# A change to a kernel

A Trainium2 kernel in raw Bass for eight cores. Each change is traced through the code before it is run; then its result is given, and at the end why.

## The inputs

From the reference program:

~~~python
kernel_name = 'mk_lm_tower_d1_tok_ids512_r4_b547d7'
~~~

The reference program's inputs, by name, type and shape, before any split over the cores:

~~~text
x: int32 [32, 512]
L0_tok_emb_weight: float32 [125, 128]
L0_tok_conv_weight: float32 [128, 1, 2]
L0_attn_attention_weights: float32 [128, 128]
L0_ffn_Ins_tk: float32 [1, 16, 128]
L0_ffn_gate_w: float32 [128, 8]
L0_ffn_expert_w: float32 [8, 128, 128]
L0_ffn_expert_b: float32 [8, 128]
L0_ffn_gamma_w: float32 [8, 128]
L0_ffn_beta_w: float32 [8, 128, 128]
L0_ffn_rmod_w: float32 [128, 8]
~~~

## The kernel

This version passes the check below. Parts that the changes do not touch are left out, as marked.

~~~python
import concourse.bass as bass
from concourse import mybir
from contextlib import ExitStack
def tower_kernel(
    nc: bass.Bass,
    tokens: bass.AP,
    emb_weight: bass.AP,
    conv_weight: bass.AP,
    attn_weight: bass.AP,
    instructions: bass.AP,
    gate_weight: bass.AP,
    expert_weight: bass.AP,
# ... lines 13 to 17 left out
):
# ... lines 19 to 23 left out
    AX = mybir.AxisListType
    B, S = tokens.shape
    V, D = emb_weight.shape
    E = gate_weight.shape[1]
    NI = instructions.shape[1]
    P = 128
    J = S // P
# ... lines 31 to 45 left out
    with ctx:
# ... lines 47 to 63 left out
        gate_w = sb("gate_w", [P, E], fp32)
        gate_hi = sb("gate_hi", [P, E], fp16)
        gate_lo = sb("gate_lo", [P, E], fp16)
# ... lines 67 to 70 left out
        expert_b = sb("expert_b", [E, D], fp32)
        beta_w = sb("beta_w", [P, E, D], fp32)
# ... lines 73 to 77 left out
        mean_of = sb("mean_of", [P, E * (P + 1)], fp32)
        own_column = sb("own_column", [E, P], fp32)
        gam_of = sb("gam_of", [E, P], fp32)
# ... lines 81 to 84 left out
        bias_row = sb("bias_row", [P, D], fp32)
# ... lines 86 to 96 left out
        weight_top = sb("weight_top", [P, 3], fp32)
        bias_max = sb("bias_max", [P, 1], fp32)
        bias_top = sb("bias_top", [P, 1], fp32)
# ... lines 100 to 103 left out
        inv_step = sb("inv_step", [P, 5], fp32)
# ... lines 105 to 113 left out
        ident = sb("ident", [P, P], fp32)
        centre = sb("centre", [P, P], fp32)
# ... lines 116 to 171 left out
        ps_y = [bank(f"ps_y{n}") for n in range(2)]
        ps_o = [bank(f"ps_o{n}") for n in range(2)]
# ... lines 174 to 176 left out
        ps_embed = [ps_a, ps_o[0], ps_o[1], ps_b]
        ps_tokens = [ps_y[0], ps_y[1], ps_y[0], ps_y[1]]
# ... lines 179 to 185 left out
        loaded = {n: sem(f"loaded_{n}") for n in ("emb", "conv", "attn", "gate", "expert", "bias", "beta", "small")}
# ... lines 187 to 192 left out
        consts_made = sem("consts_made")
        pool_setup = sem("pool_setup")
        dve_setup = sem("dve_setup")
        ident16_made = sem("ident16_made")
        sixteenth_made = sem("sixteenth_made")
        rows_cleared = sem("rows_cleared")
        rows_made = sem("rows_made")
# ... lines 200 to 215 left out
        means_out = sem("means_out")
        mean_cleared = sem("mean_cleared")
        mean_masked = sem("mean_masked")
        gam_ready = sem("gam_ready")
        scales_ready = sem("scales_ready")
        centre_made = sem("centre_made")
        gate_mm = sem("gate_mm")
        expert_mm = sem("expert_mm")
        expert_hi_done = sem("expert_hi_done")
# ... lines 225 to 230 left out
        gate_ready = sem("gate_ready")
        experts_ready = sem("experts_ready")
        gam_y_ready = sem("gam_y_ready")
        bias_scaled = sem("bias_scaled")
# ... lines 235 to 238 left out
        h_relu = sem("h_relu")
# ... lines 240 to 249 left out
        phi_done = sem("phi_done")
# ... lines 251 to 253 left out
        exp_done = sem("exp_done")
# ... lines 255 to 264 left out
        h2lo_done = sem("h2lo_done")
# ... lines 266 to 288 left out
        def y_slot(b, j):
            i = b * J + j
            first = SPARE_FROM * J
            if i < first:
                return ps_y, i - 1
            if i % 2:
                return ps_s, (i - 2 if i - 2 > first else None)
            return ps_y, (i - 2 if i - 2 >= first else first - 1)
        block = ctx.enter_context(nc.Block())
        @block.sync
        def _(sp):
            sp.dma_start(emb[0:112, :], emb_weight[0:112, :]).then_inc(loaded["emb"], 16)
            sp.dma_start(emb[112:V, :], emb_weight[112:V, :]).then_inc(loaded["emb"], 16)
            sp.dma_start(attn_w[:, :], attn_weight).then_inc(loaded["attn"], 16)
            sp.dma_start(gate_w[:, :], gate_weight).then_inc(loaded["gate"], 16)
            sp.dma_start(ins_w[:, :], instructions[0, :, :]).then_inc(loaded["small"], 16)
            sp.dma_start(gamma_w[:, :], gamma_weight).then_inc(loaded["small"], 16)
            sp.dma_start(rmod_w[:, :], rmod_weight).then_inc(loaded["small"], 16)
            sp.dma_start(expert_b[:, :], expert_bias).then_inc(loaded["bias"], 16)
            sp.dma_start(expert_w[:, :, :], expert_weight.rearrange("e l d -> l e d")).then_inc(loaded["expert"], 16)
            sp.dma_start(beta_w[:, :, :], beta_weight.rearrange("e h d -> h e d")).then_inc(loaded["beta"], 16)
            for b in range(B - 1):
                for pair in range(J // 2):
                    sp.wait_ge(finished[b][pair], 2)
                sp.dma_start(out_rows[b, :, :, :], out_sb[b][:, :, :]).then_inc(out_stored, 16)
            for half in range(2):
                js = slice(half * J // 2, (half + 1) * J // 2)
                sp.wait_ge(finished[B - 1][half], 2)
                sp.dma_start(out_rows[B - 1, :, js, :], out_sb[B - 1][:, js, :]).then_inc(out_stored, 16)
            sp.wait_ge(out_stored, 16 * (B + 1))
        @block.tensor
        def _(pe):
            def keep_warm(bank, count):
# ... lines 322 to 331 stand in the diff
                pe.wait_ge(one_made, 1)
                pe.wait_ge(loaded["conv"], 16)
                for k in range(2):
                    last = nc.tensor.transpose(ps_o[0][:, k:k + 1], conv[:, k:2 * D:2], one[:, :])
                last.then_inc(conv_mm, 1)
            def spread_conv_max():
                pe.wait_ge(ident_made, 1)
                pe.wait_ge(conv_max_found, 1)
                nc.tensor.transpose(ps_s[0][:, 0:P], conv_max[:, :].to_broadcast([P, P]), ident[:, :])\
                  .then_inc(conv_max_mm, 1)
            def spread_emb_max():
                pe.wait_ge(emb_max_found, 1)
                nc.tensor.transpose(ps_o[1][:, 0:V], emb_max[0:V, :].to_broadcast([V, P]), ident[0:V, 0:V])\
                  .then_inc(emb_max_mm, 1)
            def spread_taps():
                pe.wait_ge(taps_split, 1)
                for part, columns in enumerate((taps_hi, taps_lo)):
                    for k in range(2):
                        at = (2 * part + k) * D
                        last = nc.tensor.matmul(ps_s[1][0:V, at:at + D], columns[:, k:k + 1].to_broadcast([P, V]),
                                                ident16[:, :], start=True, stop=True)
                last.then_inc(taps_mm, 1)
            def spread_attn_max():
                pe.wait_ge(taps_split, 1)
                pe.wait_ge(attn_max_found, 1)
# ... lines 357 to 366 stand in the diff
                pe.wait_ge(onehot_ready[2], 1)
                pe.wait_ge(onehot_ready[3], 1)
                pe.wait_ge(sixteenth_made, 1)
                pe.wait_ge(loaded["small"], 48)
                nc.tensor.matmul(ps_y[0][:, 0:P], ins_w[:, :], sixteenth[:, :], start=True, stop=True)\
                  .then_inc(means_mm, 1)
                nc.tensor.transpose(ps_y[1][:, 0:E], gamma_w[:, :], ident[0:E, 0:E]).then_inc(means_mm, 1)
            def mean_products():
                pe.wait_ge(means_out, 2)
                nc.tensor.matmul(ps_y[1][:, 0:E], ins_mean[:, :], rmod_w[:, :], start=True, stop=True)
                nc.tensor.matmul(ps_y[1][:, E:2 * E], ins_mean[:, :], gamma_t[:, :], start=True, stop=True)
                nc.tensor.matmul(ps_y[1][0:E, P:2 * P], gamma_t[:, :], ins_mean[:, :], start=True, stop=True)\
# ... lines 379 to 394 stand in the diff
            def bias_products():
# ... lines 396 to 410 stand in the diff
                if b == 0:
                    pe.wait_ge(table_ready, 1)
                for part in range(2):
                    if b == 0 and part == 1:
                        pe.wait_ge(table_ready, 2)
                    for j in range(J):
                        for tap in range(2):
                            toks = onehot[b][0:V, tap + j:tap + j + J * (P - 1) + 1:J]
                            last = nc.tensor.matmul(ps_embed[b][:, j * D:(j + 1) * D], toks,
                                                    (table_hi, table_lo)[part][0:V, tap, :],
                                                    start=(part == 0 and j == 0 and tap == 0),
                                                    stop=(part == 1 and j == J - 1 and tap == 1))
                last.then_inc(h_mm, 1)
            def turn_u1(b):
                if b == 0:
                    pe.wait_ge(h_relu, 2)
                else:
                    pe.wait_ge(plo_done, b)
                for j in range(J):
                    pe.wait_ge(u1_done[b], j + 1)
                    last = nc.tensor.transpose(ps_a[:, j * P:(j + 1) * P], u1[b][:, j, 0:D], ident[:, :])
                last.then_inc(t_mm, 1)
            def project(b):
                if b == 0:
                    pe.wait_ge(attn_ready, 1)
                pe.wait_ge(utlo_done, b + 1)
                for n, (w, u) in enumerate(((attn_hi, uT_hi), (attn_hi, uT_lo), (attn_lo, uT_hi))):
                    last = nc.tensor.matmul(ps_a[:, :], w[:, :], u[b][:, :], start=(n == 0), stop=(n == 2))
                last.then_inc(p_mm, 1)
            def scores(b, t):
# ... lines 441 to 458 stand in the diff
                for t in range(J):
                    last = nc.tensor.matmul(o, probs[b % 2][:, t, s * P:(s + 1) * P], u1[b][:, t, 0:D + 1],
                                            start=(t == 0), stop=(t == J - 1))
                last.then_inc(o_mm, 1)
            def turn_h2(b, half):
                if half == 0:
                    if b == 0:
                        pe.wait_ge(h_relu, 2 * B)
                    elif b < B - 1:
                        pe.wait_ge(acc_init, b)
                    else:
                        pe.wait_ge(plo_done, B)
                pe.wait_ge(h2_done, b * 2 + half + 1)
                for j in range(half * J // 2, (half + 1) * J // 2):
                    last = nc.tensor.transpose(ps_ffn[b][:, j * P:(j + 1) * P], h2[b][:, j, :], ident[:, :])
                last.then_inc(h2_mm, 1)
            def gate(b):
                if b == 0:
                    pe.wait_ge(gate_ready, 1)
                pe.wait_ge(h2lo_done, b + 1)
                for j in range(J):
                    rows = slice(j * P, (j + 1) * P)
                    for n, (h, w) in enumerate(((h2T_hi, gate_hi), (h2T_hi, gate_lo), (h2T_lo, gate_hi))):
                        last = nc.tensor.matmul(ps_ffn[b][:, j * E:(j + 1) * E], h[b][:, rows], w[:, :],
# ... lines 483 to 489 stand in the diff
            def bias_rows(b):
                if b == 0:
                    pe.wait_ge(bias_ready, 1)
                pe.wait_ge(ct_done, b + 1)
                nc.tensor.matmul(ps_ffn[b][:, :], cT[b][:, :], bias_blocks[:, :, :], start=True, stop=True)\
                  .then_inc(b_mm, 1)
            def experts(b, j, half):
# ... lines 497 to 503 stand in the diff
                elif before >= 0:
                    if half:
                        pe.wait_ge(y_odd_done, before + 1)
                    else:
                        pe.wait_ge(acc_step[before % 2], (before // 2 + 1) * HE)
                rows = slice(j * P, (j + 1) * P)
                es = slice(half * HE, (half + 1) * HE)
                for n, (h, w) in enumerate(((h2T_hi, expert_hi), (h2T_hi, expert_lo), (h2T_lo, expert_hi))):
                    last = nc.tensor.matmul(banks[half][:, :], h[b][:, rows], w[:, es, :],
                                            start=(n == 0), stop=(n == 2))
                last.then_inc(y_odd_mm if half else y_even_mm, 1)
            pe.wait_ge(warm_made, 1)
# ... lines 516 to 518 left out
            spread_conv_max()
            keep_warm(ps_b, 1)
            spread_rows(0)
            spread_emb_max()
            spread_rows(1)
            keep_warm(ps_b, 1)
            spread_taps()
            keep_warm(ps_b, 4)
            embed(0)
            spread_attn_max()
            spread_rows(2)
            embed(1)
            spread_rows(3)
# ... lines 532 to 538 stand in the diff
            turn_u1(1)
            instruction_means()
# ... lines 541 to 563 stand in the diff
            experts(0, 0, 0)
            turn_u1(3)
            scores(2, 0)
            experts(0, 0, 1)
            attend(1, 0)
            attend(1, 1)
            attend(1, 2)
            turn_combine(0)
            attend(1, 3)
            bias_rows(0)
            scores(2, 1)
            project(3)
            turn_h2(1, 0)
# ... lines 577 to 635 left out
        def _(act):
            act.dma_start(conv[:, :], conv_weight.rearrange("d o k -> o (d k)")).then_inc(loaded["conv"], 16)
# ... lines 638 to 640 left out
            def one_hot_on_scalar(b):
                act.wait_ge(tokens_made, 1)
                act.wait_ge(rows_mm, b + 1)
                nc.scalar.activation(off[b][0:V, :], ps_y[b % 2][0:V, :], ACT.Abs, bias=minus_id[0:V, 0:1])\
# ... lines 645 to 648 left out
            def attn_out():
                act.wait_ge(loaded["attn"], 16)
                act.wait_ge(attn_scaled, 1)
                nc.scalar.activation(attn_hi[:, :], attn_w[:, :], ACT.Copy, scale=inv_step[:, 0:1])\
                  .then_inc(attn_hi_done, 1)
            def means_copy():
                act.wait_ge(means_mm, 1)
                nc.scalar.activation(ins_mean[:, :], ps_y[0][:, 0:P], ACT.Copy).then_inc(means_out, 1)
                act.wait_ge(means_mm, 2)
                nc.scalar.activation(gamma_t[:, :], ps_y[1][:, 0:E], ACT.Copy).then_inc(means_out, 1)
            def experts_hi(half):
                act.wait_ge(scales_ready, 1)
                act.wait_ge(expert_mm, half + 1)
                es = slice(half * HE, (half + 1) * HE)
                centred = ps_y[half][:, :].rearrange("p (e d) -> p e d", e=HE)
                nc.scalar.activation(expert_hi[:, es, :], centred, ACT.Copy, scale=inv_step[:, 2:3])
                nc.scalar.activation(expert_lifted[:, es, :], centred, ACT.Copy, scale=inv_step[:, 2:3])\
                  .then_inc(expert_hi_done, 1)
            def relu(b):
# ... lines 668 to 671 left out
                for half in range(halves):
                    js = slice(half * J // halves, (half + 1) * J // halves)
                    nc.scalar.activation(h1[b][:, js, :],
                                         ps_embed[b][:, :].rearrange("p (j d) -> p j d", j=J)[:, js, :], ACT.Relu,
                                         scale=h_scale[:, 0:1]).then_inc(h_relu, 2 // halves)
# ... lines 677 to 684 left out
            def p_hi(b):
                act.wait_ge(p_mm, b + 1)
                nc.scalar.activation(pT_hi[b][:, :], ps_a[:, :], ACT.Copy, scale=PROJ_SCALE).then_inc(phi_done, 1)
            def tanh(b, t):
                i = b * J + t
                act.wait_ge(s_mm, i + 1)
                if i >= 4:
                    act.wait_ge(exp_done, i // 2 - 1)
                nc.scalar.activation(th[t // 2][:, t % 2, :], ps_s[t % 2][:, :], ACT.Tanh, scale=unscale[:, 0:1])\
                  .then_inc(tanh_done, 1)
            def exp(b, pair):
# ... lines 696 to 698 left out
                nc.scalar.activation(probs[b % 2][:, 2 * pair:2 * pair + 2, :], th[pair][:, :, :], ACT.Exp)\
                  .then_inc(exp_done, 1)
# ... lines 701 to 710 left out
            def y_out(b, j):
                i = b * J + j
                if j == 0:
                    act.wait_ge(pick_step, b * PICK + PICK_Y)
                act.wait_ge(y_odd_mm, i + 1)
                if i >= 8:
                    act.wait_ge(halves_done, i - 7)
                for n in range(HE):
                    y = y_slot(b, j)[0][1][:, n * D:(n + 1) * D]
                    last = nc.scalar.activation(y_odd[i // 2 % 4][:, i % 2, n, :], y, ACT.Copy,
                                                scale=combine_y[b][:, j, HE + n:HE + n + 1])
                last.then_inc(y_odd_done, 1)
            one_hot_on_scalar(0)
            one_hot_on_scalar(1)
            relu(0)
            attn_out()
            relu(1)
            u1_hi(0)
            relu(2)
            p_hi(0)
            relu(3)
            tanh(0, 0)
            tanh(0, 1)
            norm_1(1)
            u1_hi(1)
            tanh(0, 2)
            tanh(0, 3)
            means_copy()
            exp(0, 0)
            p_hi(1)
            exp(0, 1)
            norm_1(2)
            experts_hi(0)
            u1_hi(2)
            norm_1(3)
            tanh(1, 0)
            experts_hi(1)
            tanh(1, 1)
            h2_hi(0)
            p_hi(2)
            exp(1, 0)
            tanh(1, 2)
            tanh(1, 3)
            gate_exp(0)
# ... lines 755 to 796 left out
        def _(dve):
            count = [0]
            def link(ins):
                count[0] += 1
                ins.then_inc(dve_setup, 1)
                dve.wait_ge(dve_setup, count[0])
            def powers(cols):
                link(nc.vector.tensor_scalar(step_of[:, cols].bitcast(i32), step_of[:, cols].bitcast(i32),
                                             EXPONENT_BITS, None, ALU.bitwise_and))
                link(nc.vector.reciprocal(inv_step[:, cols], step_of[:, cols]))
            def measure_emb():
                dve.wait_ge(loaded["emb"], 32)
                nc.vector.tensor_reduce(emb_max[0:V, :], emb[0:V, :], AX.X, ALU.max, apply_absolute_value=True)\
                  .then_inc(emb_max_found, 1)
            def measure_conv():
                dve.wait_ge(conv_mm, 1)
                nc.vector.tensor_reduce(conv_max[:, :], ps_o[0][:, 0:2], AX.X, ALU.max, apply_absolute_value=True)\
                  .then_inc(conv_max_found, 1)
            def quant_conv():
                dve.wait_ge(conv_max_mm, 1)
                link(nc.vector.tensor_reduce(quant_top[:, 1:2], ps_s[0][:, 0:P], AX.X, ALU.max))
                link(nc.vector.tensor_scalar(quant_step[:, 1:2], quant_top[:, 1:2], 1.0 / QMAX, None, ALU.mult))
                link(nc.vector.reciprocal(quant_inv[:, 1:2], quant_step[:, 1:2]))
            def quant_emb():
                dve.wait_ge(emb_max_mm, 1)
                link(nc.vector.tensor_reduce(quant_top[:, 0:1], ps_o[1][:, 0:V], AX.X, ALU.max))
                link(nc.vector.tensor_scalar(quant_step[:, 0:1], quant_top[:, 0:1], 1.0 / QMAX, None, ALU.mult))
                link(nc.vector.reciprocal(quant_inv[:, 0:1], quant_step[:, 0:1]))
            def split_taps():
                nc.vector.tensor_scalar(taps_coarse[:, :], ps_o[0][:, 0:2], quant_inv[:, 1:2], COARSE * ROUND,
                                        ALU.mult, ALU.add)
                link(nc.vector.tensor_scalar(taps_round[:, :], ps_o[0][:, 0:2], quant_inv[:, 1:2], ROUND,
                                             ALU.mult, ALU.add))
                link(nc.vector.tensor_scalar(taps_hi[:, :], taps_coarse[:, :], COARSE * ROUND, None, ALU.subtract))
                nc.vector.scalar_tensor_tensor(taps_lo[:, :], taps_round[:, :], ROUND, taps_hi[:, :],
                                               ALU.subtract, ALU.subtract).then_inc(taps_split, 1)
            def quantize_emb():
                link(nc.vector.tensor_scalar(emb_q[0:V, :], emb[0:V, :], quant_inv[0:V, 0:1], ROUND,
# ... lines 835 to 838 left out
            def make_table():
                dve.wait_ge(taps_mm, 1)
                rows = emb_q[0:V, :].unsqueeze(1).to_broadcast([V, 2, D])
# ... lines 842 to 845 left out
            def measure_attn():
                dve.wait_ge(loaded["attn"], 16)
                nc.vector.tensor_reduce(weight_max[:, 0:1], attn_w[:, :], AX.X, ALU.max, apply_absolute_value=True)\
                  .then_inc(attn_max_found, 1)
            def measure_gate():
                dve.wait_ge(loaded["gate"], 16)
                nc.vector.tensor_reduce(weight_max[:, 1:2], gate_w[:, :], AX.X, ALU.max, apply_absolute_value=True)\
                  .then_inc(weight_max_found, 1)
            def measure_experts():
                dve.wait_ge(loaded["expert"], 16)
                nc.vector.tensor_reduce(weight_max[:, 2:3], expert_w[:, :, :], AX.XY, ALU.max,
                                        apply_absolute_value=True).then_inc(weight_max_found, 1)
            def scale_attn():
                dve.wait_ge(attn_max_mm, 1)
                link(nc.vector.tensor_reduce(weight_top[:, 0:1], ps_s[0][:, 0:P], AX.X, ALU.max))
                link(nc.vector.tensor_scalar(step_of[:, 0:1], weight_top[:, 0:1], 1.0 / LIFT, TINY,
                                             ALU.mult, ALU.max))
                powers(slice(0, 1))
                nc.vector.tensor_scalar(unscale[:, 0:1], step_of[:, 0:1], 1.0 / (LIFT * LIFT * PROJ_SCALE),
                                        None, ALU.mult).then_inc(attn_scaled, 1)
            def make_scales():
                dve.wait_ge(h_scaled, 1)
# ... lines 868 to 874 stand in the diff
                powers(slice(1, 4))
                nc.vector.tensor_scalar(unscale[:, 1:3], step_of[:, 1:3], step_of[:, 3:4], LIFT / H_LIFT,
                                        ALU.mult, ALU.mult)
                nc.vector.tensor_scalar(unscale[:, 3:4], inv_step[:, 3:4], H_LIFT / LIFT, None, ALU.mult)\
                  .then_inc(scales_ready, 1)
            def split_attn():
                dve.wait_ge(attn_hi_done, 1)
                nc.vector.scalar_tensor_tensor(attn_lo[:, :], attn_w[:, :], inv_step[:, 0:1], attn_hi[:, :],
                                               ALU.mult, ALU.subtract).then_inc(attn_ready, 1)
# ... lines 884 to 891 stand in the diff
                dve.wait_ge(consts_made, 1)
                nc.vector.tensor_copy(router_gamma[:, :], ps_y[1][:, 0:E])
                link(nc.vector.tensor_copy(gam[:, :], ps_y[1][:, E:2 * E]))
                nc.vector.tensor_tensor(gam_of[:, :], ps_y[1][0:E, P:2 * P], own_column[:, :], ALU.mult)\
                  .then_inc(gam_ready, 1)
            def scale_gam():
                dve.wait_ge(scales_ready, 1)
                dve.wait_ge(gam_ready, 1)
                nc.vector.tensor_scalar(gam_y[:, :], gam[:, :], unscale[:, 2:3], None, ALU.mult)\
# ... lines 901 to 914 stand in the diff
                  .then_inc(bias_scaled, 1)
            def one_hot(b):
                dve.wait_ge(tokens_made, 1)
                dve.wait_ge(rows_mm, b + 1)
                nc.vector.tensor_scalar(onehot[b][0:V, 1:S + 1], ps_y[b % 2][0:V, :], vocab_id[0:V, 0:1], None,
                                        ALU.is_equal).then_inc(onehot_ready[b], 1)
            def stats_1(b):
                for j in range(J):
                    if b == 0 and j % (J // 2) == 0:
                        dve.wait_ge(h_relu, 1 + 2 * j // J)
                    elif j == 0:
                        dve.wait_ge(h_relu, 2 * b + 2)
                    last = nc.vector.bn_stats(stats1[b][:, j, :], h1[b][:, j, :])
                last.then_inc(st1_done, 1)
            def aggregate_1(b):
                dve.wait_ge(st1_done, b + 1)
                nc.vector.memset(idle[:, b:b + 1], 0.0)
                for j in range(J):
                    last = nc.vector.bn_aggr(mv1[b][:, j, :], stats1[b][:, j, :])
                last.then_inc(mv1_done, 1)
# ... lines 935 to 937 left out
            def shift_1(b):
                dve.wait_ge(rstd1_done, b + 1)
                nc.vector.scalar_tensor_tensor(shift1[b][:, :], mv1[b][:, :, 0], -1.0, rstd1[b][:, :],
                                               ALU.mult, ALU.mult).then_inc(shift1_done[b], 1)
# ... lines 942 to 950 left out
            def p_lo(b):
                dve.wait_ge(phi_done, b + 1)
                nc.vector.scalar_tensor_tensor(pT_lo[b][:, :], ps_a[:, :], PROJ_SCALE, pT_hi[b][:, :],
                                               ALU.mult, ALU.subtract).then_inc(plo_done, 1)
            def invert_sums(b, half):
                dve.wait_ge(o_mm, b * J + half * 2 + 2)
                nc.vector.reciprocal(inv_z[b][:, half, :], ps_o[half][:, D::O_STEP]).then_inc(invz_done, 1)
            def residual(b, half):
                dve.wait_ge(invz_done, b * 2 + half + 1)
                for n in range(2):
                    last = nc.vector.scalar_tensor_tensor(
                        h2[b][:, 2 * half + n, :], ps_o[half][:, n * O_STEP:n * O_STEP + D], inv_z[b][:, half, n:n + 1],
                        h1[b][:, 2 * half + n, :], ALU.mult, ALU.add)
                last.then_inc(h2_done, 1)
            def stats_2(b):
                dve.wait_ge(h2_done, b * 2 + 2)
                for j in range(J):
                    last = nc.vector.bn_stats(stats2[b][:, j, :], h2[b][:, j, :])
                last.then_inc(st2_done, 1)
            def aggregate_2(b):
                dve.wait_ge(st2_done, b + 1)
                nc.vector.memset(idle[:, B + b:B + b + 1], 0.0)
                for j in range(J):
                    last = nc.vector.bn_aggr(mv2[b][:, j, :], stats2[b][:, j, :])
                last.then_inc(mv2_done, 1)
            def h2_lo(b):
                dve.wait_ge(h2hi_done, b + 1)
                nc.vector.scalar_tensor_tensor(h2T_lo[b][:, :], ps_ffn[b][:, :], unscale[:, 3:4], h2T_hi[b][:, :],
                                               ALU.mult, ALU.subtract).then_inc(h2lo_done, 1)
            def routing(b, n):
                def over(x):
                    return x.unsqueeze(2).to_broadcast([P, J, E])
                def every_tile(x):
                    return x.unsqueeze(1).to_broadcast([P, J, E])
                if n > 1 and n != 5:
                    dve.wait_ge(route, b * ROUTE + n - 1)
                if n == 1:
                    dve.wait_ge(g_mm, b + 1)
                    dve.wait_ge(gate_scaled, b + 1)
                    ins = nc.vector.tensor_tensor(routed("gated", b),
                                                  ps_ffn[b][:, 0:J * E].rearrange("p (j e) -> p j e", j=J),
                                                  over(gate_scale[b][:, :]), ALU.mult)
                elif n == 2:
                    ins = nc.vector.tensor_tensor(routed("logits", b), routed("gated", b), every_tile(router_gamma[:, :]),
                                                  ALU.add)
                elif n == 3:
                    ins = nc.vector.tensor_reduce(top1[b][:, :], routed("logits", b), AX.X, ALU.max)
                elif n == 4:
                    ins = nc.vector.tensor_tensor(below[b][:, :, :], routed("logits", b), over(top1[b][:, :]),
                                                  ALU.subtract)
                elif n == 5:
                    ins = nc.vector.tensor_tensor(routed("below", b), routed("logits", b), over(top1[b][:, :]),
                                                  ALU.subtract)
                elif n == 6:
                    ins = nc.vector.scalar_tensor_tensor(routed("rank1", b), routed("below", b), 0.0,
                                                         first_wins[:, :, :], ALU.is_equal, ALU.mult)
                elif n == 7:
                    ins = nc.vector.tensor_reduce(best1[b][:, :], routed("rank1", b), AX.X, ALU.max)
                elif n == 8:
                    ins = nc.vector.tensor_tensor(pick1[b][:, :, :], routed("rank1", b), over(best1[b][:, :]),
                                                  ALU.is_equal)
                elif n == 9:
                    ins = nc.vector.scalar_tensor_tensor(routed("rest", b), pick1[b][:, :, :], MASKED,
                                                         routed("below", b), ALU.mult, ALU.add)
                elif n == 10:
                    ins = nc.vector.tensor_reduce(top2[b][:, :], routed("rest", b), AX.X, ALU.max)
                elif n == 11:
                    ins = nc.vector.tensor_tensor(routed("tied2", b), routed("rest", b), over(top2[b][:, :]),
                                                  ALU.is_equal)
                elif n == 12:
                    ins = nc.vector.tensor_tensor(routed("rank2", b), routed("tied2", b), first_wins[:, :, :], ALU.mult)
                elif n == 13:
                    ins = nc.vector.tensor_reduce(best2[b][:, :], routed("rank2", b), AX.X, ALU.max)
                else:
                    ins = nc.vector.tensor_tensor(routed("pick2", b), routed("rank2", b), over(best2[b][:, :]),
                                                  ALU.is_equal)
                ins.then_inc(route, 1)
            def softmax_sum(b):
                dve.wait_ge(gexp_done, b + 1)
                nc.vector.tensor_reduce(expo_sum[b][:, :], expo[b][:, :, :], AX.X, ALU.add).then_inc(zsum_done, 1)
# ... lines 1031 to 1033 left out
            def combine_weights(b, n):
                if n > 1:
                    dve.wait_ge(pick_step, b * PICK + n - 1)
                if n == 1:
                    dve.wait_ge(route, (b + 1) * ROUTE)
                    ins = nc.vector.tensor_tensor(routed("picks", b), pick1[b][:, :, :], routed("pick2", b), ALU.add)
                elif n == 2:
                    dve.wait_ge(prob_step, (b + 1) * PROB)
                    ins = nc.vector.tensor_tensor(combine_y[b][:, :, :], routed("picks", b), prob_y[b][:, :, :],
                                                  ALU.mult)
                elif n == 3:
                    ins = nc.vector.tensor_tensor(
                        cpack[b][:, :, :].rearrange("p j (h e) -> p j h e", h=2)[:, :, :, 0:E],
                        routed("picks", b).unsqueeze(2).to_broadcast([P, J, 2, E]),
                        prob_lift[b][:, :, :].unsqueeze(2).to_broadcast([P, J, 2, E]), ALU.mult)
                elif n == 4:
                    ins = nc.vector.tensor_tensor(routed("combine", b), routed("picks", b), prob_lift[b][:, :, :],
                                                  ALU.mult)
                else:
                    ins = nc.vector.tensor_tensor(cpack[b][:, :, E:2 * E], routed("combine", b), cpack[b][:, :, 0:E],
# ... lines 1054 to 1081 left out
            nc.vector.memset(mean_of[:, :], 0.0).then_inc(mean_cleared, 1)
# ... lines 1083 to 1086 left out
            quant_emb()
            quantize_emb()
            make_table()
            make_h_scale()
            measure_attn()
            scale_attn()
            stats_1(0)
            aggregate_1(0)
            split_attn()
            one_hot(2)
            one_hot(3)
            norm_1_on_vector(0)
            stats_1(1)
            aggregate_1(1)
            measure_gate()
            u1_lo(0)
            measure_experts()
            shift_1(1)
            p_lo(0)
            stats_1(2)
            aggregate_1(2)
# ... lines 1108 to 1113 stand in the diff
            take_means()
            scale_gam()
            p_lo(1)
            invert_sums(0, 0)
            split_gate()
            residual(0, 0)
            u1_lo(2)
            invert_sums(0, 1)
# ... lines 1122 to 1130 stand in the diff
            routing(0, 3)
            routing(0, 4)
            routing(0, 5)
            routing(0, 6)
            routing(0, 7)
            softmax_sum(0)
            routing(0, 8)
            softmax_inv(0)
            routing(0, 9)
            routing(0, 10)
            routing(0, 11)
            routing(0, 12)
            routing(0, 13)
# ... lines 1144 to 1306 left out
        def _(pool):
            count = [0]
            def link(ins):
                count[0] += 1
                ins.then_inc(pool_setup, 1)
                pool.wait_ge(pool_setup, count[0])
            def make_consts():
                link(nc.gpsimd.memset(ident[:, :], 0.0))
                nc.gpsimd.affine_select(out=ident[:, :], in_=ident[:, :], compare_op=ALU.not_equal, fill=1.0, base=0,
                                        pattern=[[-1, P]], channel_multiplier=1).then_inc(ident_made, 1)
                pool.wait_ge(ident_made, 1)
                nc.gpsimd.tensor_copy(ident16[:, :], ident[:, :]).then_inc(ident16_made, 1)
# ... lines 1319 to 1322 left out
                for b in range(B):
                    last = nc.gpsimd.memset(onehot[b][:, 0:1], 0.0)
                last.then_inc(tokens_made, 1)
                pool.wait_ge(y_loaded, 16)
                pool.wait_ge(rows_cleared, 1)
                nc.gpsimd.tensor_scalar(y_row[0:B, :], y[:, :], float(V - 1), -1.0, ALU.min, ALU.max)\
                  .then_inc(rows_made, 1)
                nc.gpsimd.tensor_scalar(centre[:, :], ident[:, :], 1.0 / D, None, ALU.subtract)\
                  .then_inc(centre_made, 1)
# ... lines 1332 to 1337 left out
                link(nc.gpsimd.memset(own_column[:, :], 0.0))
# ... lines 1339 to 1344 left out
                link(nc.gpsimd.affine_select(out=in_block[:, :], in_=in_block[:, :], compare_op=ALU.is_ge, fill=0.0,
# ... lines 1346 to 1349 left out
                for b in range(B):
                    nc.gpsimd.memset(cpack[b][:, :, :], 0.0)
                    last = nc.gpsimd.memset(u1[b][:, :, D:D + 4], 1.0)
                last.then_inc(consts_made, 1)
            def mask_means():
                pool.wait_ge(mean_cleared, 1)
                pool.wait_ge(means_out, 1)
                nc.gpsimd.tensor_copy(mean_of[:, :].rearrange("p (e c) -> p e c", e=E)[:, :, 0:P:E],
                                      ins_mean[:, :].rearrange("p (e c) -> p e c", e=E)).then_inc(mean_masked, 1)
            def experts_lo(half):
                pool.wait_ge(expert_hi_done, half + 1)
# ... lines 1361 to 1363 left out
            def split_bias():
                pool.wait_ge(bias_scaled, 1)
                lift_bias = inv_step[:, 4:5].to_broadcast([P, D])
                nc.gpsimd.tensor_tensor(bias_lifted[:, :], bias_row[:, :], lift_bias, ALU.mult)
                link(nc.gpsimd.tensor_tensor(bias_hi[:, :], bias_row[:, :], lift_bias, ALU.mult))
                link(nc.gpsimd.tensor_tensor(bias_taken[:, :], bias_hi[:, :], minus_lo[:, :].to_broadcast([P, D]),
                                             ALU.mult))
                link(nc.gpsimd.tensor_tensor(bias_part[:, :], bias_lifted[:, :], bias_taken[:, :], ALU.add))
                nc.gpsimd.tensor_tensor(bias_blocks[:, :, :], bias_part[:, :].unsqueeze(1).to_broadcast([P, J, D]),
                                        in_block[:, :].unsqueeze(2).to_broadcast([P, J, D]), ALU.mult)\
# ... lines 1374 to 1381 left out
            def rstd_2(b):
# ... lines 1383 to 1387 left out
                if b == 0:
                    pool.wait_ge(scales_ready, 1)
                pool.wait_ge(rstd2_done, b + 1)
                nc.gpsimd.tensor_tensor(gate_scale[b][:, :], rstd2[b][:, :], unscale[:, 1:2].to_broadcast([P, J]),
                                        ALU.mult).then_inc(gate_scaled, 1)
            def over(x):
                return x.unsqueeze(2).to_broadcast([P, J, E])
            def probabilities(b):
# ... lines 1396 to 1404 left out
                step(nc.gpsimd.tensor_tensor(expo_gam[b][:, :, :], expo[b][:, :, :],
                                             gam_y[:, :].unsqueeze(1).to_broadcast([P, J, E]), ALU.mult))
# ... lines 1407 to 1421 left out
                    pool.wait_ge(finished[b - 2][j // 2], 2)
                pool.wait_ge(halves_done, i + tiles)
                nc.gpsimd.tensor_tensor(odd_sum[pair % 4][:, j % 2:j % 2 + tiles, :], halves[:, :, 0, :],
                                        halves[:, :, 1, :], ALU.add).then_inc(odd_added, tiles)
            def finish_on_pool(b, j, tiles):
                i = b * J + j
                js = slice(j, j + tiles)
                for n in range(tiles):
                    pool.wait_ge(acc_step[(j + n) % 2], (i // 2 + 1) * HE)
                pool.wait_ge(odd_added, i + tiles)
                nc.gpsimd.tensor_tensor(out_sb[b][:, js, :], acc[b][:, js, :],
                                        odd_sum[i // 2 % 4][:, j % 2:j % 2 + tiles, :], ALU.add)\
                  .then_inc(finished[b][j // 2], tiles)
            make_consts()
            rstd_1(0)
            rstd_1(1)
            rstd_1(2)
            rstd_1(3)
            mask_means()
            experts_lo(0)
            experts_lo(1)
            split_bias()
            rstd_2(0)
            probabilities(0)
            rstd_2(1)
            probabilities(1)
            add_odd(0, 0, 2)
            finish_on_pool(0, 0, 2)
            rstd_2(2)
            add_odd(0, 2, 2)
            probabilities(2)
            rstd_2(3)
            finish_on_pool(0, 2, 2)
            add_odd(1, 0, 2)
            add_odd(1, 2, 2)
# ... lines 1457 to 1492 left out
~~~

## The check

Each version is built for the chip and then run in the instruction-level simulator with its race detector on. The run must end, and the outputs must be finite and agree with the reference within bounds. A version can fail by a data race, a semaphore race, a deadlock, NaN or inf, wrong values, a read of memory that it has not written, or a refusal by the build. The simulator fills memory that was never written with NaN and refuses most reads of bytes that still belong to an earlier tile.

## Change 1, to the kernel above

~~~diff
--- before.py
+++ after.py
@@ -322,10 +322,11 @@
                 for n in range(count):
                     nc.tensor.matmul(bank[:, 0:256], warm[:, 0:P], warm[:, 0:256], start=True, stop=True)
             def spread_rows(b):
-                pe.wait_ge(ident16_made, 1)
+                if b == 0:
+                    pe.wait_ge(ident16_made, 1)
+                    pe.wait_ge(rows_made, 1)
                 if b >= 2:
                     pe.wait_ge(onehot_ready[b - 2], 1)
-                pe.wait_ge(rows_made, 1)
                 nc.tensor.matmul(ps_y[b % 2][0:V, :], ident16[:, b:b + 1].to_broadcast([P, V]), y_row[:, :],
                                  start=True, stop=True).then_inc(rows_mm, 1)
             def turn_conv():
@@ -357,10 +358,10 @@
                 nc.tensor.transpose(ps_s[0][:, 0:P], weight_max[:, 0:1].to_broadcast([P, P]), ident[:, :])\
                   .then_inc(attn_max_mm, 1)
             def spread_weight_max():
-                pe.wait_ge(means_out, 2)
+                pe.wait_ge(h_relu, 4)
                 pe.wait_ge(weight_max_found, 2)
                 for n in range(2):
-                    last = nc.tensor.transpose(ps_y[0][:, n * P:(n + 1) * P],
+                    last = nc.tensor.transpose(ps_o[0][:, n * P:(n + 1) * P],
                                                weight_max[:, n + 1:n + 2].to_broadcast([P, P]), ident[:, :])
                 last.then_inc(weight_max_mm, 1)
             def instruction_means():
@@ -379,16 +380,16 @@
                   .then_inc(means_mm, 1)
             def centre_gate():
                 pe.wait_ge(centre_made, 1)
-                pe.wait_ge(gam_ready, 1)
-                nc.tensor.matmul(ps_y[1][:, 0:E], centre[:, :], gate_w[:, :], start=True, stop=True)\
+                pe.wait_ge(scales_ready, 1)
+                nc.tensor.matmul(ps_o[0][:, 2 * P:2 * P + E], centre[:, :], gate_w[:, :], start=True, stop=True)\
                   .then_inc(gate_mm, 1)
             def centre_experts(half):
-                pe.wait_ge(loaded["expert"], 16)
-                pe.wait_ge(centre_made, 1)
                 if half:
-                    pe.wait_ge(gate_ready, 1)
+                    pe.wait_ge(gam_ready, 1)
                 else:
-                    pe.wait_ge(scales_ready, 1)
+                    pe.wait_ge(loaded["expert"], 16)
+                    pe.wait_ge(centre_made, 1)
+                    pe.wait_ge(means_out, 2)
                 es = slice(half * HE, (half + 1) * HE)
                 nc.tensor.matmul(ps_y[half][:, :], centre[:, :], expert_w[:, es, :], start=True, stop=True)\
                   .then_inc(expert_mm, 1)
@@ -396,15 +397,15 @@
                 pe.wait_ge(mean_masked, 1)
                 pe.wait_ge(loaded["beta"], 16)
                 pe.wait_ge(loaded["bias"], 16)
-                pe.wait_ge(expert_hi_done, 2)
+                pe.wait_ge(h_relu, 6)
                 for e in range(E):
-                    nc.tensor.matmul(ps_y[0][:, 0:D], mean_of[:, e * P:(e + 1) * P], beta_w[:, e, :], start=(e == 0), stop=False)
+                    nc.tensor.matmul(ps_o[1][:, 0:D], mean_of[:, e * P:(e + 1) * P], beta_w[:, e, :], start=(e == 0), stop=False)
                 pe.wait_ge(gam_ready, 1)
-                nc.tensor.matmul(ps_y[0][:, 0:D], gam_of[:, :], expert_b[:, :], start=False, stop=True)\
+                nc.tensor.matmul(ps_o[1][:, 0:D], gam_of[:, :], expert_b[:, :], start=False, stop=True)\
                   .then_inc(bias_mm, 1)
             def spread_bias_max():
                 pe.wait_ge(bias_max_found, 1)
-                nc.tensor.transpose(ps_y[0][:, 0:P], bias_max[:, :].to_broadcast([P, P]), ident[:, :])\
+                nc.tensor.transpose(ps_o[1][:, D:D + P], bias_max[:, :].to_broadcast([P, P]), ident[:, :])\
                   .then_inc(bias_max_mm, 1)
             def embed(b):
                 pe.wait_ge(onehot_ready[b], 1)
@@ -441,18 +442,20 @@
                 i = b * J + t
                 if i >= 2:
                     pe.wait_ge(tanh_done, i - 1)
-                pe.wait_ge(phi_done, b + 1)
+                if t == 0:
+                    pe.wait_ge(phi_done, b + 1)
                 for n, (u, p) in enumerate(((uT_hi, pT_hi), (uT_lo, pT_hi), (uT_hi, pT_lo))):
-                    if n == 2:
+                    if t == 0 and n == 2:
                         pe.wait_ge(plo_done, b + 1)
                     last = nc.tensor.matmul(ps_s[t % 2][:, :], u[b][:, t * P:(t + 1) * P], p[b][:, :],
                                             start=(n == 0), stop=(n == 2))
                 last.then_inc(s_mm, 1)
             def attend(b, s):
-                pe.wait_ge(exp_done, (b + 1) * J // 2)
+                if s == 0:
+                    pe.wait_ge(exp_done, (b + 1) * J // 2)
                 if s % 2 == 0:
                     if b == 0:
-                        pe.wait_ge(h_relu, 4 + s // 2 * 2)
+                        pe.wait_ge((gate_ready, bias_scaled)[s // 2], 1)
                     else:
                         pe.wait_ge(h2_done, (b - 1) * 2 + 1 + s // 2)
                 o = ps_o[s // 2][:, (s % 2) * O_STEP:(s % 2) * O_STEP + D + 1]
@@ -483,7 +486,8 @@
                                                 start=(n == 0), stop=(n == 2))
                 last.then_inc(g_mm, 1)
             def turn_combine(b):
-                pe.wait_ge(consts_made, 1)
+                if b == 0:
+                    pe.wait_ge(consts_made, 1)
                 pe.wait_ge(pick_step, (b + 1) * PICK)
                 nc.tensor.transpose(ps_ffn[b][:, 0:P // 2].bitcast(fp16),
                                     cpack[b][:, :, :].rearrange("p j c -> p (j c)"), ident16[:, :]).then_inc(ct_mm, 1)
@@ -497,7 +501,8 @@
                 if b == 0 and j == 0:
                     pe.wait_ge(experts_ready, 2)
                     pe.wait_ge(bias_ready, 1)
-                pe.wait_ge(h2lo_done, b + 1)
+                if j == 0:
+                    pe.wait_ge(h2lo_done, b + 1)
                 banks, before = y_slot(b, j)
                 if before is None:
                     pe.wait_ge(tanh_done, B * J)
@@ -532,7 +537,13 @@
             keep_warm(ps_b, 4)
             turn_u1(0)
             embed(2)
+            spread_weight_max()
+            bias_products()
             project(0)
+            centre_gate()
+            centre_experts(0)
+            spread_bias_max()
+            centre_experts(1)
             embed(3)
             scores(0, 0)
             scores(0, 1)
@@ -541,23 +552,17 @@
             scores(0, 2)
             scores(0, 3)
             project(1)
-            spread_weight_max()
             mean_products()
             attend(0, 0)
             attend(0, 1)
-            centre_experts(0)
-            centre_gate()
             turn_u1(2)
             attend(0, 2)
             attend(0, 3)
             scores(1, 0)
             scores(1, 1)
-            centre_experts(1)
-            bias_products()
             turn_h2(0, 0)
             turn_h2(0, 1)
             project(2)
-            spread_bias_max()
             scores(1, 2)
             scores(1, 3)
             gate(0)
@@ -868,7 +873,7 @@
                 link(nc.vector.tensor_scalar(step_of[:, 3:4], h_scale[:, :], H1_STEPS / LIFT, ATTENDED_MAX / LIFT,
                                              ALU.mult, ALU.add))
                 dve.wait_ge(weight_max_mm, 1)
-                link(nc.vector.tensor_reduce(weight_top[:, 1:3], ps_y[0][:, 0:2 * P].rearrange("p (n q) -> p n q", n=2),
+                link(nc.vector.tensor_reduce(weight_top[:, 1:3], ps_o[0][:, 0:2 * P].rearrange("p (n q) -> p n q", n=2),
                                              AX.X, ALU.max))
                 link(nc.vector.tensor_scalar(step_of[:, 1:3], weight_top[:, 1:3], 1.0 / LIFT, TINY,
                                              ALU.mult, ALU.max))
@@ -884,8 +889,8 @@
             def split_gate():
                 dve.wait_ge(scales_ready, 1)
                 dve.wait_ge(gate_mm, 1)
-                link(nc.vector.tensor_scalar(gate_hi[:, :], ps_y[1][:, 0:E], inv_step[:, 1:2], None, ALU.mult))
-                nc.vector.scalar_tensor_tensor(gate_lo[:, :], ps_y[1][:, 0:E], inv_step[:, 1:2], gate_hi[:, :],
+                link(nc.vector.tensor_scalar(gate_hi[:, :], ps_o[0][:, 2 * P:2 * P + E], inv_step[:, 1:2], None, ALU.mult))
+                nc.vector.scalar_tensor_tensor(gate_lo[:, :], ps_o[0][:, 2 * P:2 * P + E], inv_step[:, 1:2], gate_hi[:, :],
                                                ALU.mult, ALU.subtract).then_inc(gate_ready, 1)
             def take_means():
                 dve.wait_ge(means_mm, 3)
@@ -901,14 +906,14 @@
                   .then_inc(gam_y_ready, 1)
             def measure_bias():
                 dve.wait_ge(bias_mm, 1)
-                link(nc.vector.tensor_copy(bias_row[:, :], ps_y[0][:, 0:D]))
+                link(nc.vector.tensor_copy(bias_row[:, :], ps_o[1][:, 0:D]))
                 nc.vector.tensor_reduce(bias_max[:, :], bias_row[:, :], AX.X, ALU.max, apply_absolute_value=True)\
                   .then_inc(bias_max_found, 1)
             def scale_bias():
                 dve.wait_ge(consts_made, 1)
                 nc.vector.tensor_reduce(minus_lo[:, :], lo_rows[:, :, :], AX.XY, ALU.min)
                 dve.wait_ge(bias_max_mm, 1)
-                link(nc.vector.tensor_reduce(bias_top[:, :], ps_y[0][:, 0:P], AX.X, ALU.max))
+                link(nc.vector.tensor_reduce(bias_top[:, :], ps_o[1][:, D:D + P], AX.X, ALU.max))
                 link(nc.vector.tensor_scalar(step_of[:, 4:5], bias_top[:, :], 1.0 / LIFT, TINY, ALU.mult, ALU.max))
                 powers(slice(4, 5))
                 nc.vector.tensor_scalar(unscale[:, 4:5], step_of[:, 4:5], 1.0 / LIFT, None, ALU.mult)\
@@ -1108,6 +1113,8 @@
             stats_1(3)
             aggregate_1(3)
             shift_1(2)
+            measure_bias()
+            scale_bias()
             u1_lo(1)
             shift_1(3)
             make_scales()
@@ -1122,9 +1129,7 @@
             residual(0, 1)
             stats_2(0)
             aggregate_2(0)
-            measure_bias()
             h2_lo(0)
-            scale_bias()
             p_lo(2)
             routing(0, 1)
             routing(0, 2)
~~~

### Trace

1. Hunks in order.
- `spread_rows`: the waits on `ident16_made` and `rows_made` move under `b == 0`.
- `spread_weight_max`: output moves from `ps_y[0]` to `ps_o[0][:, 0:256]`; its wait becomes `h_relu >= 4`.
- `centre_gate`: output moves to `ps_o[0][:, 256:256+E]`; it waits on `scales_ready`.
- `centre_experts`: half 0 waits on `loaded["expert"]`, `centre_made` and `means_out >= 2`; half 1 waits on `gam_ready`.
- `bias_products`, `spread_bias_max`: outputs move to `ps_o[1]`; the first waits on `h_relu >= 6`.
- `scores`, `attend`, `turn_combine`, `experts`: repeated waits kept only for the first call; `attend(0, s)` waits on `gate_ready` or `bias_scaled`.
- PE call order: `spread_weight_max`, `bias_products`, `centre_gate`, `centre_experts`, `spread_bias_max` move up around `project(0)`.
- DVE readers follow the new banks; `measure_bias` and `scale_bias` move ahead of `u1_lo(1)` and `make_scales`.

2. Does dropping the later waits in `spread_rows` lose an order? The semaphores `ident16_made` and `rows_made` are waited for on the PE queue at `b = 0`. Calls 1, 2 and 3 sit later on the same queue, so the values have been reached. The same holds for `phi_done` and `plo_done` in `scores` at `t = 0`, for `exp_done` at `s = 0`, for `h2lo_done` at `j = 0`, and for `centre_made` in `centre_experts(0)`, which precedes half 1. For `scores(b, 1)`, the wait was passed in `scores(b, 0)`. These close.

3. Is `spread_weight_max` reachable at its new place, after `embed(2)`? It waits on `h_relu >= 4`. On ACT, `relu(0)` and `relu(1)` raise it to 4, and both precede `p_hi(0)`; `embed(0)` and `embed(1)` are earlier on PE. It also waits on `weight_max_found >= 2`. On DVE, `measure_gate`, `u1_lo(0)`, `measure_experts` come before `p_lo(0)`. The body of `u1_lo` is left out; by its name it follows `turn_u1(0)`, already issued on PE. No printed line makes these depend on a later PE instruction, so PE gets past this call. Bank `ps_o[0]` was read by `quant_conv`'s companions and, as `ps_embed[1]`, by `relu(1)`, which `h_relu >= 4` covers.

4. PE next meets `bias_products`. Its first line is `pe.wait_ge(mean_masked, 1)`. Who increments it? In `mask_means` on Pool, the `tensor_copy` into `mean_of` carries `.then_inc(mean_masked, 1)`, after `pool.wait_ge(means_out, 1)`. The semaphore `means_out` is incremented in `means_copy` on ACT, after `act.wait_ge(means_mm, 1)`. The first increment of `means_mm` is on the matmul of `ins_w` with `sixteenth` in `instruction_means`, on PE.

5. Where does `instruction_means()` stand on PE? The hunk gives `turn_u1(0)`, `embed(2)`, `spread_weight_max()`, `bias_products()`, `project(0)`, `centre_gate()`, `centre_experts(0)`, `spread_bias_max()`, `centre_experts(1)`, `embed(3)`, `scores(0, 0)`, `scores(0, 1)`; then come the unchanged lines `turn_u1(1)` and `instruction_means()`. So the producer is behind the waiter on the same queue. A PE wait blocks the sequencer; the reorder window pulls only LDWEIGHTS ahead and cannot step over an unmet wait in the stream.

6. Could an earlier, unprinted call of `instruction_means` save it? Three lines after `warm_made` are left out. But the function waits on `onehot_ready[2]` and `onehot_ready[3]`. Those come from DVE `one_hot(2)` and `one_hot(3)`, which need `rows_mm` of 3 and 4, raised by the printed calls `spread_rows(2)` and `spread_rows(3)` further down. A call in the left-out lines would itself block. So the printed call is the only workable one, and it is after `bias_products`.

7. The cycle by numbers: PE sits at `mean_masked >= 1` with value 0. Pool has run up to `mask_means` at best and sits at `means_out >= 1` or in an earlier `rstd_1`. ACT issues `relu(2)`, then `p_hi(0)` waits on `p_mm >= 1`, and `project(0)` is behind `bias_products` on PE. So ACT never even reaches `means_copy()`. DVE stops at `p_lo(0)`, waiting on `phi_done >= 1`. SP waits on `finished[0][0]`. No engine can move: a deadlock independent of timing.

8. Are there more such cycles? In `bias_products`, `pe.wait_ge(gam_ready, 1)` needs DVE `take_means`, which waits on `means_mm >= 3`, reached only with `mean_products`, later on PE. The same `gam_ready` is waited on in `centre_experts(1)`, and `means_out >= 2` in `centre_experts(0)`, both ahead of `instruction_means` or `mean_products`. Each one closes a loop of its own.

9. A fourth: DVE now runs `measure_bias()`, `scale_bias()`, and only then `make_scales()`. The call `scale_bias` waits on `bias_max_mm`, from `spread_bias_max` on PE. That follows `centre_gate`, which waits on `scales_ready`, raised at the end of `make_scales`. So DVE waits for PE and PE for DVE, even without step 4.

10. Bank use, briefly. The new columns fit: `ps_o[0]` uses 256 + E columns and `ps_o[1]` uses D + 128. `spread_bias_max` at `D:D + P` is a different column range from the bias sum, and `measure_bias` has read that sum before `bias_max_found`. In `ps_o[0]`, the DVE read of the weight maxima ends before `scales_ready`, which `centre_gate` waits for, so no PE write meets that read. `attend(0, 0)` waits on `gate_ready` and `attend(0, 2)` on `bias_scaled`, both after the DVE reads. No race is found here, and the run would not reach most of it.

11. Weighing: no finding competes with the cycle. The PE wait at `mean_masked` in `bias_products` precedes, on its own queue, the instruction that starts the chain to it, on every schedule. Nothing before that point shows a race or an unwritten read. The forecast is that the version stops for ever.

Verdict before the run: it deadlocks (chance of passing: 2 in 100).

### Result

The version deadlocked.

~~~text
DeadlockException: Deadlock detected!
simulate(): machine quiescent with 22 timeline(s) still parked — deadlock:
  core 0 I-1012: parked on SemWait { wait: SyncWait { sync_type: semaphore, id: 183, ant_name: Some("phi_done"), wait_mode: sem_ge_imm, wait_value: Some(1), wait_reg: None }, receive_overhead_ns: 7 }
  core 0 I-1570: parked on SemWait { wait: SyncWait { sync_type: semaphore, id: 165, ant_name: Some("mv1_done"), wait_mode: sem_ge_imm, wait_value: Some(3), wait_reg: None }, receive_overhead_ns: 35 }
[cut]
~~~

## Trying a fix

Steps 4, 8 and 9 found it: PE holds, so `p_lo(0)` keeps `phi_done` at 0 and `aggregate_1(2)` cannot give `mv1_done` 3. The message is cut. Calls must follow their producers; `split_gate` must also precede `invert_sums(0, 0)`, since `attend(0, 0)` now needs `gate_ready`.

~~~diff
--- before.py
+++ after.py
@@ -539,10 +539,5 @@
             embed(2)
             spread_weight_max()
-            bias_products()
             project(0)
-            centre_gate()
-            centre_experts(0)
-            spread_bias_max()
-            centre_experts(1)
             embed(3)
             scores(0, 0)
@@ -554,4 +549,9 @@
             project(1)
             mean_products()
+            centre_gate()
+            bias_products()
+            centre_experts(0)
+            centre_experts(1)
+            spread_bias_max()
             attend(0, 0)
             attend(0, 1)
@@ -1114,6 +1114,4 @@
             aggregate_1(3)
             shift_1(2)
-            measure_bias()
-            scale_bias()
             u1_lo(1)
             shift_1(3)
@@ -1122,6 +1120,8 @@
             scale_gam()
             p_lo(1)
+            split_gate()
+            measure_bias()
+            scale_bias()
             invert_sums(0, 0)
-            split_gate()
             residual(0, 0)
             u1_lo(2)
~~~

The PE calls now follow `mean_products`, and DVE runs `make_scales`, `take_means`, `split_gate`, `measure_bias` and `scale_bias` before it needs `attend(0, 0)`. Each printed wait then has its producer ahead of it. The new columns of `ps_o` are read before `gate_ready` and `bias_scaled`, which `attend` awaits. The remaining risk is an order hidden in a left-out body, or a race from one of the dropped waits that the deadlock masked; neither looks probable. Chance of passing: 85 in 100.

The patched version passed the check.

The run confirms the new call orders as a whole; no hunk ran alone, and the patched version was not run on a chip. The patch cures the fault but gives up the early place around `project(0)` for every moved call except `spread_weight_max()`. "`p_lo(0)` keeps `phi_done` at 0" is false: `p_lo(0)` waits for it, and `p_hi(0)` on ACT, which would raise it, is stuck at `p_mm`.

## Why change 1 failed

A wait on an in-order queue needs its whole chain of producers to be free of later instructions of that queue. The order of the calls in the code decides this. Before the change, `instruction_means()` and `mean_products()` stood ahead of `bias_products()`, and `make_scales()` and `take_means()` ahead of `measure_bias()`.

A chip would be harmed too: the Trainium skill's page on debugging hangs lists unsatisfiable semaphore waits as a cause of kernel hangs (not run).

The trace in hindsight. The forecast was right. Steps 4, 5 and 7 decided it. Of the two places that step 7 allows for Pool, the message fits the second, "in an earlier `rstd_1`": `rstd_1(2)` stands before `mask_means` and likely needs `mv1_done` 3 (its body is left out). The printed part of the message does not show PE's own wait on `mean_masked`; that link comes from the code.

Step 6 handled left-out lines by argument, which the result supports. The cycles of steps 8 and 9 were never reached; the patched version has neither. Step 8 did not mention that DVE's order has `measure_bias()` before `take_means()`, which alone blocks `gam_ready`.

Step 10 noted that `attend(0, 0)` waits on `gate_ready`, but not the cycle this makes: `split_gate()` stood behind `invert_sums(0, 0)`, which waits for `o_mm >= 2` from `attend(0, 0)` and `attend(0, 1)`. The first try named that order and mended it.

To carry over. When calls are moved earlier on an in-order queue, or a wait is given a new semaphore, follow each wait back through every engine to its first producer, and check that no link stands behind a moved call or behind a call it now holds up.
